# A change to a kernel

A Trainium2 kernel in raw Bass. Each change is traced through the code before it is run; then its result is given, and at the end why.

## The inputs

From the reference program:

~~~python
kernel_name = 'mk_conv_attn_hybrid_d2_conv_nchw256_r4_00a84d'
~~~

The reference program's inputs, by name, type and shape:

~~~text
x: float32 [4, 64, 16, 16]
L0_conv_Wg: float32 [32, 64]
L0_conv_bg: float32 [32]
L0_conv_Wt: float32 [32, 64]
L0_conv_bt: float32 [32]
L0_conv_Wp: float32 [32, 64]
L0_conv_bp: float32 [32]
L0_conv_Wo: float32 [64, 32]
L0_conv_bo: float32 [64]
L1_attn_W_attn: float32 [64, 192]
L1_attn_W_proj: float32 [64, 64]
L1_ffn_Wr: float32 [64, 8]
L1_ffn_br: float32 [8]
L1_ffn_W1: float32 [8, 64, 64]
L1_ffn_b1: float32 [8, 64]
L1_ffn_g1: float32 [8, 64]
L1_ffn_be1: float32 [8, 64]
L1_ffn_m1: float32 [8, 64]
L1_ffn_v1: float32 [8, 64]
L1_ffn_W2: float32 [8, 64, 64]
L1_ffn_b2: float32 [8, 64]
L1_ffn_g2: float32 [8, 64]
L1_ffn_be2: float32 [8, 64]
L1_ffn_m2: float32 [8, 64]
L1_ffn_v2: float32 [8, 64]
L1_ffn_Wo: float32 [8, 64, 64]
L1_ffn_bo: float32 [8, 64]
~~~

## The kernel

This version passes the check below. Parts that the changes do not touch are left out, as marked.

~~~python
from contextlib import ExitStack
import numpy as np
import concourse.bass as bass
from concourse import mybir
F32 = mybir.dt.float32
F32R = mybir.dt.float32r
BF16 = mybir.dt.bfloat16
ALU = mybir.AluOpType
ACT = mybir.ActivationFunctionType
X = mybir.AxisListType.X
P = 128
MASKED = -3.0e38
EPS_LN = 1e-5
EPS_BN = 1e-3
SHAPES = dict(B=4, C=64, CI=32, E=8)
ROWS = {"conv": SHAPES["C"] + 1}
ROLE_THETA, ROLE_PHI, ROLE_Q, ROLE_K = range(4)
PACKS = {
    "conv": (("th4", 256), ("vx", 129), ("g", 65), ("woT", 64)),
    "ident": (("ident", 128), ("roles", 4), ("experts", 8)),
    "attn": (("qk", 256), ("v", 64), ("proj", 64), ("causal", 128), ("bn", 40)),
    "ffn": (("w1", 512), ("w2", 512), ("wo", 256), ("wr", 8), ("br", 8), ("bo", 128)),
}
def columns(pack):
    at, start = {}, 0
    for name, n in PACKS[pack]:
        at[name] = slice(start, start + n)
        start += n
    return at, start
def laid_out(inputs):
    w = {n: np.asarray(inputs[n]) for n in inputs}
    C, CI, E = SHAPES["C"], SHAPES["CI"], SHAPES["E"]
# ... lines 33 to 37 left out
    B, N = w["x"].shape[0], w["x"].shape[2] * w["x"].shape[3]
# ... lines 39 to 83 left out
def conv_attention_moe(nc, a):
    B, C, H, W = a["out"].shape
    N = H * W
    CI, E = SHAPES["CI"], SHAPES["E"]
    NB = N // P
    HEADS, HS = 4, C // 4
    PAIRS = E * C // P
    assert (B, C, N, CI, NB, E, PAIRS) == (4, 64, 256, 32, 2, 8, 4)
    SB = 2
    HW = 2 * HS
    CX = 2 * C + 1
    with ExitStack() as ctx:
        def sb(name, shape, dt=F32):
            return ctx.enter_context(nc.sbuf_tensor(name, shape, dt))
        def ps(name, shape):
            return ctx.enter_context(nc.psum_tensor(name, shape, F32))
        def sem(name):
            return ctx.enter_context(nc.semaphore(name))
# ... lines 102 to 122 left out
        ones_r = sb("ones_r", [P, P], F32R)
# ... lines 124 to 134 left out
        def per_batch(name, shape, dt=F32):
            return [sb(f"{name}{b}", shape, dt) for b in range(B)]
        def two(name, shape, dt=F32):
            return [sb(f"{name}{i}", shape, dt) for i in range(2)] * (B // 2)
        x1 = sb("x1", [C + 1, B, N])
        f_tmp = per_batch("f_tmp", [P, 2, N], F32R)
        th_s = per_batch("th_s", [P, N], F32R)
        ph_s = per_batch("ph_s", [P, N], F32R)
        vx = per_batch("vx", [P, NB, CX])
        m1 = per_batch("m1", [P, NB])
        diag1 = per_batch("diag1", [P, NB, P], F32R)
        p1 = per_batch("p1", [P, NB, N])
# ... lines 147 to 149 left out
        ln = [dict(st=per_batch(f"ln{i}_st", [P, NB, 6]), mv=per_batch(f"ln{i}_mv", [P, NB, 2]),
                   var=per_batch(f"ln{i}_var", [P, NB]), rs=per_batch(f"ln{i}_rs", [P, NB]),
                   xs=per_batch(f"ln{i}_xs", [P, NB, 2, C]))
              for i in range(2)]
# ... lines 154 to 175 left out
        cw = sb("cw", [P, N])
        h2 = sb("h2", [P, PAIRS, B * N])
        o_sb = sb("o_sb", [P, B // SB, N])
        A = ps("A", [P, 3, 512])
        PR = [ps(f"PR{i}", [P, 512]) for i in range(2)]
        Q = [ps(f"Q{i}", [P, 512]) for i in range(2)]
        M = ps("M", [P, 512])
        sums = [A[:, 2, 0:N], PR[0][:, 0:N]]
        pv1 = [Q[(b + 1) % 2][:, 0:NB * (C + 1)].rearrange("p (n c) -> p n c", n=NB) for b in range(B)]
        vps = M[:, 0:NB * C]
        pv2 = M[:, N:2 * N]
        uT = M[:, 0:N]
        yTps = M[0:C, N:2 * N]
        x_in = [sem(f"x_in{i}") for i in range(2)]
        conv_in, ident_in, attn_in, ffn_in, out_done = map(
            sem, ("conv_in", "ident_in", "attn_in", "ffn_in", "out_done"))
        warm_ok = sem("warm_ok")
        filled = sem("filled")
        v_const = sem("v_const")
        vx_w, vxw_ok = sem("vx_w"), sem("vxw_ok")
        bn_step, bn_pow, wr_ok, sel_ok = map(sem, ("bn_step", "bn_pow", "wr_ok", "sel_ok"))
        f_ps, vx_ps, f_rnd, f_split, vx_ok = map(sem, ("f_ps", "vx_ps", "f_rnd", "f_split", "vx_ok"))
        s1_ps, m1_ok, d1_ok, s1t_ps, p1_ok, pv1_ps, r1_ok, t1_ok = map(
            sem, ("s1_ps", "m1_ok", "d1_ok", "s1t_ps", "p1_ok", "pv1_ps", "r1_ok", "t1_ok"))
        for i, l in enumerate(ln):
            for n in ("stats", "aggr", "eps", "pow", "xs", "T", "TT"):
                l["s_" + n] = sem(f"ln{i}_s_{n}")
        q_ps, k_ps, v_ps, q_rnd, k_rnd, k_split, q_ok, k_ok, v_ok = map(
            sem, ("q_ps", "k_ps", "v_ps", "q_rnd", "k_rnd", "k_split", "q_ok", "k_ok", "v_ok"))
        s2a_ps, s2b_ps, m2_ok, d2a_ok, d2b_ok, s2t_ps, p2_ok = map(
            sem, ("s2a_ps", "s2b_ps", "m2_ok", "d2a_ok", "d2b_ok", "s2t_ps", "p2_ok"))
        pv2_ps, u_ok, uT_ps, r2_ok, y2_ok, yT_ps, y_ok, pj_ps, t2_ok = map(
            sem, ("pv2_ps", "u_ok", "uT_ps", "r2_ok", "y2_ok", "yT_ps", "y_ok", "pj_ps", "t2_ok"))
        rows_done = sem("rows_done")
        layer_ps, relu_ok, xsum_ok = map(sem, ("layer_ps", "relu_ok", "xsum_ok"))
        g_ps, g_step, g_exp, g_ok, gT_ps, gT_ok, wb_ps, cw_ps, cw_ok = map(
            sem, ("g_ps", "g_step", "g_exp", "g_ok", "gT_ps", "gT_ok", "wb_ps", "cw_ps", "cw_ok"))
        gated, l3_ps, o_ok = map(sem, ("gated", "l3_ps", "o_ok"))
        STEPS, LAG = 13, 2
        FILL = {"loads": 10, 1: 4, 4: 4, "router": 2}
        def schedule(even, odd):
            for slot in range(STEPS + LAG * (B - 1)):
                for step in (even, odd)[slot % 2]:
                    b = (slot - int(step)) // LAG
                    if 0 <= b < B:
                        yield step, b
        def diagonal(engine, out, m):
            n = m.shape[1]
            return engine.tensor_tensor(out, neg_ident[:, :].unsqueeze(1).to_broadcast([P, n, P]),
                                        m.unsqueeze(2).to_broadcast([P, n, P]), ALU.mult)
        def own_columns(v2_b, start):
            return v2_b[:, :, :, start:start + HS]
        SETS = [(0, 1), (2,), (3,)]
        SET_ENDS = {batches[-1]: s for s, batches in enumerate(SETS[:-1])}
        LAYERS = 2 * PAIRS
        def layer(s, i, q):
            n = LAYERS * s + PAIRS * i + q
            return n, (Q if s == len(SETS) - 1 else PR)[n % 2][:, 0:len(SETS[s]) * N]
        def columns_of(s):
            return slice(SETS[s][0] * N, (SETS[s][-1] + 1) * N)
        block = ctx.enter_context(nc.Block())
        @block.sync
        def _(sp):
            sp.dma_start(x1[:, 0, :], a["x1"][:, 0, :]).then_inc(x_in[0], 16)
            sp.dma_start(x1[:, 1:B, :], a["x1"][:, 1:B, :]).then_inc(x_in[1], 16)
            sp.dma_start(packs["attn"][:, :], a["pack_attn"]).then_inc(attn_in, 16)
            sp.dma_start(packs["ffn"][:, :], a["pack_ffn"]).then_inc(ffn_in, 16)
            ov = a["out"].rearrange("(s t) c h w -> s (t c) (h w)", t=SB)
            for s in range(B // SB):
                sp.wait_ge(o_ok, s + 1)
                sp.dma_start(ov[s], o_sb[:, s, :]).then_inc(out_done, 16)
            sp.wait_ge(out_done, 16 * (B // SB))
        @block.gpsimd
        def _(pool):
            pool.memset(ones_f[:, :], 1.0).then_inc(filled, 1)
            pool.memset(half[:, :], -0.5).then_inc(filled, 1)
            for i in range(2):
                pool.memset(own_columns(v2[i], HS), 1.0).then_inc(filled, 1)
            def root(i, b):
                pool.wait_ge(ln[i]["s_eps"], b + 1)
                pool.tensor_tensor(ln[i]["rs"][b][:, :], ln[i]["var"][b][:, :], half[:, 0:NB],
                                   ALU.pow).then_inc(ln[i]["s_pow"], 1)
            for step, b in schedule(even=(10, 6), odd=(9, 7, 3, 1)):
                if step == 1:
                    if b == 0:
                        pool.wait_ge(v_const, 2)
                        pool.wait_ge(filled, 2)
                    pool.wait_ge(m1_ok, b + 1)
                    diagonal(pool, diag1[b][:, :, :], m1[b][:, :]).then_inc(d1_ok, 1)
                if step == 3:
                    root(0, b)
                if step == 7 and b == 0:
                    pool.wait_ge(bn_step, 1)
                    pool.tensor_tensor(bn_rs[:, :, :].rearrange("p a q -> p (a q)"),
# ... lines 270 to 278 left out
                if step == 10 and 0 < b < B - 1:
                    pool.wait_ge(ln[1]["s_TT"], b + 1)
                    if b > 1:
                        pool.wait_ge(xsum_ok, b - 1)
# ... lines 283 to 286 left out
        def _(act):
            act.dma_start(packs["conv"][:, :], a["pack_conv"]).then_inc(conv_in, 16)
            act.dma_start(packs["ident"][:, :], a["pack_ident"]).then_inc(ident_in, 16)
            def copy(out, in_):
                return act.activation(out, in_, ACT.Copy)
            act.wait_ge(vx_w, 1)
            copy(conv_vx[:, 0:C], Q[1][0:C + 1, 0:C]).then_inc(vxw_ok, 1)
            def relu(s, i, q):
                n, bank = layer(s, i, q)
                out = (h2 if i else h1)[:, q, columns_of(s)]
                act.wait_ge(layer_ps, n + 1)
                act.activation(out, bank, ACT.Relu, bias=bn_c[:, i, q:q + 1],
                               scale=bn_s[:, i, q:q + 1]).then_inc(relu_ok, 1)
            def xT_copy(i, b, out, bank):
                act.wait_ge(ln[i]["s_T"], b + 1)
                copy(out, bank[:, 0:N]).then_inc(ln[i]["s_TT"], 1)
            for step, b in schedule(even=(12, 10, 8, 8.2, 4, 2, 0, 0.1), odd=(11, 7, 5, 5.1, 5.2, 5.3)):
                if step == 0:
                    act.wait_ge(f_ps, b + 1)
                    copy(f_tmp[b][:, :, :], Q[b % 2][:, :].rearrange("p (t n) -> p t n", t=2)).then_inc(f_rnd, 1)
                if step == 0.1:
                    act.wait_ge(vx_ps, b + 1)
                    copy(vx[b][:, :, :], PR[0][:, 0:NB * CX].rearrange("p (n c) -> p n c", n=NB)).then_inc(vx_ok, 1)
                if step == 2:
                    act.wait_ge(s1t_ps, b + 1)
                    act.activation(p1[b][:, :, :], Q[b % 2][:, :].rearrange("p (n i) -> p n i", n=NB),
                                   ACT.Exp).then_inc(p1_ok, 1)
                if step == 4:
                    xT_copy(0, b, xT[b][:, :], PR[1])
                if step == 5:
                    act.wait_ge(v_ps, b + 1)
                    act.wait_ge(filled, 3 + b % 2)
                    if b > 1:
                        act.wait_ge(pv2_ps, b - 1)
                    copy(own_columns(v2[b], 0), vps.rearrange("p (n h d) -> p n h d", n=NB, h=HEADS)).then_inc(v_ok, 1)
                if step == 5.1:
                    if b > 1:
                        act.wait_ge(q_ok, b - 1)
                    act.wait_ge(q_ps, b + 1)
                    copy(qk_tmp[b][:, 0, :], PR[0][:, :]).then_inc(q_rnd, 1)
                if step == 5.2:
                    if b > 1:
                        act.wait_ge(k_ok, b - 1)
                    act.wait_ge(k_ps, b + 1)
                    copy(qk_tmp[b][:, 1, :], PR[1][:, :]).then_inc(k_rnd, 1)
                if step == 5.3:
                    act.wait_ge(k_split, b + 1)
                    copy(k_s[b][:, :, :].rearrange("p g n -> p (g n)"), PR[1][:, :]).then_inc(k_ok, 1)
                if step == 7:
                    if b > 1:
# ... lines 337 to 344 left out
                    copy(u_s[b][:, :], pv2).then_inc(u_ok, 1)
                if step == 8.2:
                    act.wait_ge(yT_ps, b + 1)
                    copy(yT[b][:, :], yTps).then_inc(y_ok, 1)
                if step == 10:
                    xT_copy(1, b, x2T[:, b, :], Q[1])
                if step in (11, 12) and b in SET_ENDS:
                    act.wait_ge(bn_step, 5)
                    for q in range(PAIRS):
                        relu(SET_ENDS[b], step - 11, q)
            last = len(SETS) - 1
            act.wait_ge(g_step, 2)
            act.activation(ge[:, :, :], gl[:, :, :], ACT.Exp).then_inc(g_exp, 1)
            for q in range(PAIRS - 1):
                relu(last, 0, q)
            act.wait_ge(gT_ps, 1)
            copy(gwT[:, :], M[0:2 * E, N:2 * N]).then_inc(gT_ok, 1)
            relu(last, 0, PAIRS - 1)
            relu(last, 1, 0)
            act.wait_ge(cw_ps, 1)
            copy(cw[:, :], M[:, 0:N]).then_inc(cw_ok, 1)
            for q in range(1, PAIRS):
                relu(last, 1, q)
        @block.vector
        def _(v):
            def mul_add(out, in0, scalar, in1):
                return v.scalar_tensor_tensor(out=out, in0=in0, scalar=scalar, in1=in1, op0=ALU.mult, op1=ALU.add)
            v.memset(warm[:, :], 0.0).then_inc(warm_ok, 1)
            v.memset(ones_r[:, :].bitcast(F32), 1.0).then_inc(v_const, 1)
            v.wait_ge(ident_in, 16)
            v.tensor_scalar(neg_ident[:, :], ident, -1.0, None, ALU.mult).then_inc(v_const, 1)
            v.tensor_copy(ident_bf[:, :], ident).then_inc(v_const, 1)
            v.tensor_scalar(minus_hi[:, :], ident, role[ROLE_K], None, ALU.mult).then_inc(v_const, 1)
            def mask_constant():
                v.wait_ge(attn_in, 16)
                v.tensor_copy(causal_bf[:, :], packs["attn.causal"]).then_inc(v_const, 1)
            def norm_parameters(part):
                g, bb, m, var, be = (bn[:, :, j, :] for j in range(5))
                if part == 0:
                    v.wait_ge(attn_in, 16)
                    v.tensor_scalar(bn_var[:, :, :], var, EPS_BN, None, ALU.add).then_inc(bn_step, 1)
                    v.tensor_tensor(bn_d[:, :, :], bb, m, ALU.subtract).then_inc(bn_step, 1)
                    return
# ... lines 388 to 393 left out
            def expert_weights():
                v.wait_ge(ffn_in, 16)
                v.tensor_copy(pair_sel[:, :, :], packs["ident.experts"][0:2 * E, :].unsqueeze(2).to_broadcast([2 * E, E, C]))\
                    .then_inc(sel_ok, 1)
                v.tensor_scalar(wr4[:, :], wr, 1.0 / B, None, ALU.mult).then_inc(wr_ok, 1)
            def layer_norm(i, b, t, ready):
                l = ln[i]
                v.wait_ge(ready, b + 1)
                for n in range(NB):
                    v.bn_stats(l["st"][b][:, n, :], t[:, n, :]).then_inc(l["s_stats"], 1)
                for n in range(NB):
                    v.wait_ge(l["s_stats"], NB * b + n + 1)
                    v.bn_aggr(l["mv"][b][:, n, :], l["st"][b][:, n, :]).then_inc(l["s_aggr"], 1)
                v.wait_ge(l["s_aggr"], NB * (b + 1))
                v.tensor_scalar(l["var"][b][:, :], l["mv"][b][:, :, 1], EPS_LN, None, ALU.add).then_inc(l["s_eps"], 1)
            def normed(i, b, t):
                l = ln[i]
                v.wait_ge(l["s_pow"], b + 1)
                for n in range(NB):
                    v.tensor_scalar(l["xs"][b][:, n, :, :], t[:, n, :].unsqueeze(1).to_broadcast([P, 2, C]),
                                    l["mv"][b][:, n, 0:1], l["rs"][b][:, n:n + 1],
                                    ALU.subtract, ALU.mult).then_inc(l["s_xs"], 1)
            for step, b in schedule(even=(6, 8.1, 6.1, 6.2, 8, 2, 0), odd=(9, 9.1, 7, 5.1, 3, 3.1, 1)):
                if step == 0:
                    v.wait_ge(f_rnd, b + 1)
                    for i, (out, r) in enumerate(((th_s, ROLE_THETA), (ph_s, ROLE_PHI))):
                        mul_add(out[b][:, :], f_tmp[b][:, i, :].bitcast(F32), role[r],
                                Q[b % 2][:, i * N:(i + 1) * N]).then_inc(f_split, 1)
                if step == 1:
                    v.wait_ge(s1_ps, b + 1)
                    v.tensor_reduce(m1[b][:, :], Q[(b + 1) % 2][:, :].rearrange("p (n j) -> p n j", n=NB), X,
                                    ALU.max).then_inc(m1_ok, 1)
                if step == 2 and b == 0:
                    mask_constant()
                    norm_parameters(0)
                if step == 3:
                    v.wait_ge(pv1_ps, b + 1)
                    v.reciprocal(r1[b][:, :], pv1[b][:, :, C]).then_inc(r1_ok, 1)
                    v.wait_ge(r1_ok, b + 1)
                    v.wait_ge(vx_ok, b + 1)
                    for n in range(NB):
                        i = mul_add(t1[b][:, n, :], pv1[b][:, n, 0:C], r1[b][:, n:n + 1], vx[b][:, n, C + 1:CX])
                    i.then_inc(t1_ok, 1)
                    layer_norm(0, b, t1[b], t1_ok)
                if step == 3.1:
# ... lines 439 to 443 left out
                if step == 5.1:
                    v.wait_ge(q_rnd, b + 1)
                    mul_add(q_s[b][:, :, :].rearrange("p g n -> p (g n)"), qk_tmp[b][:, 0, :].bitcast(F32),
                            role[ROLE_Q], PR[0][:, :]).then_inc(q_ok, 1)
                if step == 6:
                    v.wait_ge(s2a_ps, b + 1)
                    v.tensor_reduce(m2[b][:, 0, :], A[:, 0, :].rearrange("p (h j) -> p h j", h=HEADS), X,
                                    ALU.max).then_inc(m2_ok, 1)
                if step == 6.1:
                    v.wait_ge(s2b_ps, 2 * (b + 1))
                    v.tensor_reduce(m2[b][:, 1, :].rearrange("p (g t) -> p t g", t=2),
                                    A[:, 1:3, :].rearrange("p t (g j) -> p t g j", g=2), X,
                                    ALU.max).then_inc(m2_ok, 1)
                if step == 6.2:
                    if b > 1:
# ... lines 459 to 463 left out
                if step == 8.1:
# ... lines 465 to 468 left out
                    v.tensor_tensor(y2[b][:, :, :, :], by_head[:, :, :, 0:HS],
                                    r2[b][:, :, :].unsqueeze(3).to_broadcast([P, NB, HEADS, HS]),
                                    ALU.mult).then_inc(y2_ok, 1)
                if step == 9:
                    v.wait_ge(pj_ps, b + 1)
                    v.tensor_tensor(t2[b][:, :, :], Q[0][:, 0:NB * C].rearrange("p (n c) -> p n c", n=NB),
                                    t1[b][:, :, :], ALU.add).then_inc(t2_ok, 1)
                    layer_norm(1, b, t2[b], t2_ok)
                if step == 9.1:
                    normed(1, b, t2[b])
            v.wait_ge(g_ps, 1)
            logits = M[:, 0:NB * E].rearrange("p (n e) -> p n e", n=NB)
            v.tensor_reduce(gm[:, :], logits, X, ALU.max).then_inc(g_step, 1)
            v.wait_ge(g_step, 1)
            v.tensor_tensor(gl[:, :, :], logits, gm[:, :].unsqueeze(2).to_broadcast([P, NB, E]),
# ... lines 484 to 495 left out
            for s in range(B // SB):
                for q in range(PAIRS):
                    v.wait_ge(relu_ok, layer(len(SETS) - 1 if s else 0, 1, q)[0] + 1)
                    v.wait_ge(wb_ps, q // 2 + 1)
                    h = h2[:, q, SB * N * s:SB * N * (s + 1)].rearrange("p (b n) -> p b n", b=SB)
# ... lines 501 to 508 left out
        def _(pe):
            def mm(out, lhsT, rhs, start=True, stop=True, **k):
                return pe.matmul(out, lhsT, rhs, start=start, stop=stop, **k)
            def keep_busy(step, bank):
                for _ in range(FILL[step]):
                    mm(bank, warm[:, 0:P], warm[:, 0:bank.shape[-1]])
            pe.wait_ge(warm_ok, 1)
            keep_busy("loads", M[:, :])
            pe.wait_ge(conv_in, 16)
            mm(Q[1][0:C + 1, 0:C], conv_g, conv_woT).then_inc(vx_w, 1)
            logits = [M[:, n * E:(n + 1) * E] for n in range(NB)]
            def transposed(i, b, bank):
                pe.wait_ge(ln[i]["s_xs"], NB * (b + 1))
                for n in range(NB):
                    last = pe.transpose(bank[:, n * P:(n + 1) * P],
                                        ln[i]["xs"][b][:, n, :, :].rearrange("p t c -> p (t c)"), ident)
                last.then_inc(ln[i]["s_T"], 1)
            def residual(b):
                pe.wait_ge(t2_ok, b + 1)
                for n in range(NB):
                    side = (b % SB) * C
                    mm(sums[b // SB][side:side + C, n * P:(n + 1) * P], t2[b][:, n, :], ident, start=(n == 0),
                       stop=False)
            def expert_layer(s, i, q):
                n, bank = layer(s, i, q)
                free = 0 if s == len(SETS) - 1 and i == 0 and q < 2 else n - 1
                ready = layer(s, 0, q)[0] + 1 if i else 0
                if max(free, ready) > 0:
                    pe.wait_ge(relu_ok, max(free, ready))
                if i == 0:
                    copy = slice((q % 2) * C, (q % 2) * C + C)
                    last = mm(bank, w1[copy, q * P:(q + 1) * P],
                              x2T[copy, :, :].rearrange("p b n -> p (b n)")[:, columns_of(s)])
                else:
                    last = mm(bank, w2[:, q, :], h1[:, q, columns_of(s)])
                last.then_inc(layer_ps, 1)
            for step, b in schedule(even=(12, 10, 8, 6, 8.1, 4, 8.2, 2, 2.1, 0, 0.1), odd=(11, 9, 7, 7.1, 5, 5.1, 3, 5.2, 1)):
                if step == 0:
                    pe.wait_ge(x_in[min(b, 1)], 16)
                    if b > 0:
                        pe.wait_ge(m1_ok, b)
                    for i in range(2):
                        last = mm(Q[b % 2][:, i * N:(i + 1) * N], conv_th4[:, i, :], x1[:, b, :])
                    last.then_inc(f_ps, 1)
                if step == 0.1:
                    if b == 0:
                        pe.wait_ge(vxw_ok, 1)
                    else:
                        pe.wait_ge(vx_ok, b)
                    if b >= 3:
                        pe.wait_ge(q_ok, b - 2)
                    for n in range(NB):
                        last = mm(PR[0][:, n * CX:(n + 1) * CX], x1[:, b, n * P:(n + 1) * P], conv_vx)
                    last.then_inc(vx_ps, 1)
                if step == 1:
                    if b > 0:
                        pe.wait_ge(p1_ok, b)
                    if b == 0:
                        pe.wait_ge(vxw_ok, 1)
                    keep_busy(step, Q[(b + 1) % 2][:, :])
                    pe.wait_ge(f_split, 2 * (b + 1))
                    for n in range(NB):
                        last = mm(Q[(b + 1) % 2][:, n * N:(n + 1) * N], th_s[b][:, n * P:(n + 1) * P], ph_s[b][:, :])
                    last.then_inc(s1_ps, 1)
                if step == 2:
                    if b > 0:
                        pe.wait_ge(t1_ok, b)
                    for n in range(NB):
                        mm(Q[b % 2][:, n * N:(n + 1) * N], ph_s[b][:, n * P:(n + 1) * P], th_s[b][:, :],
                           start=(n == 0), stop=False)
                if step == 2.1:
                    pe.wait_ge(d1_ok, b + 1)
                    for n in range(NB):
                        last = mm(Q[b % 2][:, n * N:(n + 1) * N], ones_r[:, :],
                                  diag1[b][:, :, :].rearrange("p n i -> p (n i)"), start=False, stop=(n == NB - 1))
                    last.then_inc(s1t_ps, 1)
                if step == 3:
                    if b < B - 1:
                        pe.wait_ge(f_split, 2 * (b + 2))
                    else:
                        pe.wait_ge(t2_ok, 1)
                    pe.wait_ge(p1_ok, b + 1)
                    pe.wait_ge(vx_ok, b + 1)
                    for i in range(NB):
                        for j in range(NB):
                            last = mm(pv1[b][:, i, :], p1[b][:, j, i * P:(i + 1) * P], vx[b][:, j, 0:C + 1],
                                      start=(j == 0), stop=(j == NB - 1))
                    last.then_inc(pv1_ps, 1)
                if step == 4:
                    if b > 0:
                        pe.wait_ge(k_ok, b)
                    if b == 0:
                        pe.wait_ge(ident_in, 16)
                    keep_busy(step, PR[1][:, :])
                    transposed(0, b, PR[1])
                if step == 5:
                    if b > 1:
                        pe.wait_ge(y_ok, b - 1)
                    if b == 0:
                        pe.wait_ge(attn_in, 16)
                    pe.wait_ge(ln[0]["s_TT"], b + 1)
                    for n in range(NB):
                        last = mm(vps[:, n * C:(n + 1) * C], xT[b][0:C, n * P:(n + 1) * P], attn_v)
                    last.then_inc(v_ps, 1)
                if step == 5.1:
                    pe.wait_ge(ln[0]["s_TT"], b + 1)
                    pe.wait_ge(vx_ok, min(b + 3, B))
                    for g in range(2):
                        for i in range(2):
                            copy = slice(i * C, i * C + C)
                            last = mm(PR[i][:, g * N:(g + 1) * N], attn_qk[copy, g * P:(g + 1) * P], xT[b][copy, :],
                                      start=(g == 0), stop=(g == 1))
                            if g == 1:
# ... lines 622 to 628 left out
                def rows(s, h, cols):
                    return s[b][64 * (h % 2):64 * (h % 2) + 64, h // 2, cols]
                def scores(bank, t, g, left, right, left_cols, right_cols, start):
                    return mm(bank[:, g, :], rows(left, 2 * g + t, left_cols), rows(right, 2 * g + t, right_cols),
                              start=start, stop=False)
                def mask(out, left, right, heads, stop):
                    return mm(out, left[:, :], right[:, :].unsqueeze(1).to_broadcast([P, heads, P]), start=False,
                              stop=stop)
                first, second, both = slice(0, P), slice(P, N), slice(0, N)
                if step == 6:
                    if b > 0:
                        pe.wait_ge(p2_ok, 2 * b)
                    else:
                        pe.wait_ge(v_const, 5)
                    pe.wait_ge(q_ok, b + 1)
                    pe.wait_ge(k_ok, b + 1)
                    mixed = A[:, 0, :].rearrange("p (g t j) -> p t g j", g=2, t=2)
                    wide = [A[:, 1 + t, :].rearrange("p (g j) -> p g j", g=2) for t in range(2)]
                    scores(mixed[:, 0, :, :], 0, 0, q_s, k_s, first, first, True)
                    scores(wide[1], 1, 0, q_s, k_s, second, both, True)
                    scores(mixed[:, 0, :, :], 0, 1, q_s, k_s, first, first, False).then_inc(rows_done, 1)
# ... lines 650 to 675 left out
                if step == 7.1:
# ... lines 677 to 679 left out
                    for t in range(2):
                        last = mm(A[:, t, :].rearrange("p (g i) -> p g i", g=2), ones_r[:, :], by_head[:, t, :, :],
                                  start=False)
                        if t == 0:
                            last.then_inc(s2t_ps, 1)
                    mm(A[:, 2, :].rearrange("p (h i) -> p h i", h=HEADS), ones_r[:, :], diag2[b][:, :, 1, :],
                       start=False).then_inc(s2t_ps, 1)
                if step == 8:
                    pe.wait_ge(v_ok, min(b + 2, B))
                    if b > 0:
                        pe.wait_ge(y_ok, b)
                    for k, order in ((0, (0, 2, 1, 3)), (1, (0, 1, 2, 3))):
                        for h in order:
                            bank = 2 if k else h % 2
                            if h < 2:
                                pe.wait_ge(p2_ok, 2 * b + 1 + min(bank, 1))
                            weights = p2[b][:, 2, h * P:(h + 1) * P] if k else \
                                p2[b][:, bank, (h // 2) * N:(h // 2 + 1) * N]
                            last = mm(pv2[HW * h:HW * (h + 1), (second if k else both)], v2[b][:, k, h, :], weights,
                                      start=(k == 0), stop=(k == 1))
                    last.then_inc(pv2_ps, 1)
                    if b == B - 1:
                        for early in range(SB):
                            residual(early)
                if step == 8.1:
                    pe.wait_ge(u_ok, b + 1)
                    for n in range(NB):
                        last = pe.transpose(uT[:, n * P:(n + 1) * P], u_s[b][:, n * P:(n + 1) * P], ident)
                    last.then_inc(uT_ps, 1)
                if step == 8.2:
                    pe.wait_ge(y2_ok, b + 1)
                    for n in range(NB):
                        last = pe.transpose(yTps[:, n * P:(n + 1) * P], y2[b][:, n, :, :].rearrange("p h d -> p (h d)"),
                                            ident)
                    last.then_inc(yT_ps, 1)
                if step == 9:
                    pe.wait_ge(m1_ok, B)
                    if b > 0:
                        pe.wait_ge(t2_ok, b)
                        pe.wait_ge(t1_ok, B)
                    pe.wait_ge(y_ok, b + 1)
                    for n in range(NB):
                        last = mm(Q[0][:, n * C:(n + 1) * C], yT[b][:, n * P:(n + 1) * P], attn_proj)
                    last.then_inc(pj_ps, 1)
                if step == 10:
                    pe.wait_ge(p1_ok, B)
                    if b > 0:
                        pe.wait_ge(ln[1]["s_TT"], b)
                    if b == B - 1:
                        pe.wait_ge(xsum_ok, B - 2)
                        pe.wait_ge(wr_ok, 1)
                        pe.wait_ge(y_ok, B)
                        for n in range(NB):
                            mm(logits[n], xsum[B - 3][0:C, n * P:(n + 1) * P], wr4[0:C, :], start=(n == 0), stop=False)
                            mm(logits[n], ones_f[0:1, :], br, start=False, stop=False)
                    transposed(1, b, Q[1])
                if step in (11, 12) and b in SET_ENDS:
                    if step == 11:
                        pe.wait_ge(q_ok, B)
                        pe.wait_ge(k_ok, B)
                        pe.wait_ge(ln[1]["s_TT"], b + 1)
                        pe.wait_ge(ffn_in, 16)
                    for q in range(PAIRS):
                        expert_layer(SET_ENDS[b], step - 11, q)
            def third_layer(s, q):
                pe.wait_ge(gated, PAIRS * s + q + 1)
                for t in range(SB):
                    b = SB * s + t
                    last = mm(sums[s][t * C:t * C + C, :], wo[:, q, :], h2[:, q, b * N:(b + 1) * N], start=False,
                              stop=(q == PAIRS - 1))
                if q == PAIRS - 1:
                    last.then_inc(l3_ps, 1)
            last_set = len(SETS) - 1
            pe.wait_ge(t2_ok, B)
            keep_busy("router", Q[0][:, :])
            pe.wait_ge(ln[1]["s_TT"], B)
            for n in range(NB):
                last = mm(logits[n], x2T[0:C, B - 1, n * P:(n + 1) * P], wr4[0:C, :], start=False,
# ... lines 758 to 772 left out
            for q in range(PAIRS):
                last = mm(A[:, q // 2, (q % 2) * N:(q % 2 + 1) * N],
                          pair_sel[:, 2 * q:2 * q + 2, :].rearrange("e t c -> e (t c)"), gwT[:, :])
                if q % 2:
                    last.then_inc(wb_ps, 1)
            mm(M[:, 0:N], bo, gwT[:, :].bitcast(F32)).then_inc(cw_ps, 1)
            for q in range(PAIRS):
                expert_layer(last_set, 1, q)
# ... lines 781 to 783 left out
def kernel(**inputs):
# ... lines 785 to 789 left out
    for name, v in laid_out(inputs).items():
        arrays[f"in_{name}_dram"] = v
        args[name] = nc.dram_tensor(f"in_{name}_dram", v.shape, _mybir.dt.from_np(v.dtype), kind="ExternalInput").ap()
    args["out"] = nc.dram_tensor("out_0_dram", inputs["x"].shape, _mybir.dt.float32, kind="ExternalOutput").ap()
# ... lines 794 to 797 left out
~~~

## The check

Each version is built for the chip and then run in the instruction-level simulator with its race detector on. The run must end, and the outputs must be finite and agree with the reference within bounds. A version can fail by a data race, a semaphore race, a deadlock, NaN or inf, wrong values, a read of memory that it has not written, or a refusal by the build. The simulator fills memory that was never written with NaN and refuses most reads of bytes that still belong to an earlier tile.

## Change 1, to the kernel above

~~~diff
--- before.py
+++ after.py
@@ -181,7 +181,7 @@
         Q = [ps(f"Q{i}", [P, 512]) for i in range(2)]
         M = ps("M", [P, 512])
         sums = [A[:, 2, 0:N], PR[0][:, 0:N]]
-        pv1 = [Q[(b + 1) % 2][:, 0:NB * (C + 1)].rearrange("p (n c) -> p n c", n=NB) for b in range(B)]
+        pv1 = [A[:, (b + 1) % 2, 0:NB * (C + 1)].rearrange("p (n c) -> p n c", n=NB) for b in range(B)]
         vps = M[:, 0:NB * C]
         pv2 = M[:, N:2 * N]
         uT = M[:, 0:N]
@@ -211,14 +211,28 @@
         g_ps, g_step, g_exp, g_ok, gT_ps, gT_ok, wb_ps, cw_ps, cw_ok = map(
             sem, ("g_ps", "g_step", "g_exp", "g_ok", "gT_ps", "gT_ok", "wb_ps", "cw_ps", "cw_ok"))
         gated, l3_ps, o_ok = map(sem, ("gated", "l3_ps", "o_ok"))
-        STEPS, LAG = 13, 2
-        FILL = {"loads": 10, 1: 4, 4: 4, "router": 2}
-        def schedule(even, odd):
-            for slot in range(STEPS + LAG * (B - 1)):
-                for step in (even, odd)[slot % 2]:
-                    b = (slot - int(step)) // LAG
-                    if 0 <= b < B:
-                        yield step, b
+        FILL = {"loads": 10, "router": 2}
+        CONV_STEPS = 4
+        ATTN_SLOT = {4: 4, 5: 5, 6: 7, 7: 8, 8: 9, 9: 10, 10: 11}
+        FFN_SLOT = {11.0: 13, 11.1: 14, 12.0: 15, 12.1: 15, 12.2: 15, 12.3: 16,
+                    13.0: 16, 13.1: 16, 14.0: 16, 14.1: 16, 14.2: 17, 14.3: 17}
+        FFN_PIECES = {11.0: (0, 0, (0, 1)), 11.1: (0, 0, (2, 3)),
+                      12.0: (0, 1, (0,)), 12.1: (0, 1, (1,)), 12.2: (0, 1, (2,)), 12.3: (0, 1, (3,)),
+                      13.0: (1, 0, (0, 1)), 13.1: (1, 0, (2, 3)),
+                      14.0: (1, 1, (0,)), 14.1: (1, 1, (1,)), 14.2: (1, 1, (2,)), 14.3: (1, 1, (3,))}
+        SLOTS = 1 + max(FFN_SLOT.values())
+        def slot_of(step, b):
+            if step in FFN_SLOT:
+                return FFN_SLOT[step] if b == 0 else None
+            if step < CONV_STEPS:
+                return int(step) + b
+            return ATTN_SLOT[int(step)] + 2 * b
+        def schedule(*order):
+            for slot in range(SLOTS):
+                for step in order:
+                    for b in range(B):
+                        if slot_of(step, b) == slot:
+                            yield step, b
         def diagonal(engine, out, m):
             n = m.shape[1]
             return engine.tensor_tensor(out, neg_ident[:, :].unsqueeze(1).to_broadcast([P, n, P]),
@@ -226,7 +240,6 @@
         def own_columns(v2_b, start):
             return v2_b[:, :, :, start:start + HS]
         SETS = [(0, 1), (2,), (3,)]
-        SET_ENDS = {batches[-1]: s for s, batches in enumerate(SETS[:-1])}
         LAYERS = 2 * PAIRS
         def layer(s, i, q):
             n = LAYERS * s + PAIRS * i + q
@@ -255,7 +268,7 @@
                 pool.wait_ge(ln[i]["s_eps"], b + 1)
                 pool.tensor_tensor(ln[i]["rs"][b][:, :], ln[i]["var"][b][:, :], half[:, 0:NB],
                                    ALU.pow).then_inc(ln[i]["s_pow"], 1)
-            for step, b in schedule(even=(10, 6), odd=(9, 7, 3, 1)):
+            for step, b in schedule(9, 6, 10, 7, 3, 1):
                 if step == 1:
                     if b == 0:
                         pool.wait_ge(v_const, 2)
@@ -300,7 +313,8 @@
             def xT_copy(i, b, out, bank):
                 act.wait_ge(ln[i]["s_T"], b + 1)
                 copy(out, bank[:, 0:N]).then_inc(ln[i]["s_TT"], 1)
-            for step, b in schedule(even=(12, 10, 8, 8.2, 4, 2, 0, 0.1), odd=(11, 7, 5, 5.1, 5.2, 5.3)):
+            for step, b in schedule(10, 8, 12.0, 0, 2, 0.1, 5.1, 5.2, 8.2, 12.1, 12.2, 5, 5.3, 11.0, 7, 11.1, 12.3,
+                                    13.0, 13.1, 14.0, 14.1, 4, 14.2, 14.3):
                 if step == 0:
                     act.wait_ge(f_ps, b + 1)
                     copy(f_tmp[b][:, :, :], Q[b % 2][:, :].rearrange("p (t n) -> p t n", t=2)).then_inc(f_rnd, 1)
@@ -309,7 +323,7 @@
                     copy(vx[b][:, :, :], PR[0][:, 0:NB * CX].rearrange("p (n c) -> p n c", n=NB)).then_inc(vx_ok, 1)
                 if step == 2:
                     act.wait_ge(s1t_ps, b + 1)
-                    act.activation(p1[b][:, :, :], Q[b % 2][:, :].rearrange("p (n i) -> p n i", n=NB),
+                    act.activation(p1[b][:, :, :], Q[(b + 1) % 2][:, :].rearrange("p (n i) -> p n i", n=NB),
                                    ACT.Exp).then_inc(p1_ok, 1)
                 if step == 4:
                     xT_copy(0, b, xT[b][:, :], PR[1])
@@ -348,10 +362,11 @@
                     copy(yT[b][:, :], yTps).then_inc(y_ok, 1)
                 if step == 10:
                     xT_copy(1, b, x2T[:, b, :], Q[1])
-                if step in (11, 12) and b in SET_ENDS:
+                if step in FFN_PIECES:
+                    s, i, pairs = FFN_PIECES[step]
                     act.wait_ge(bn_step, 5)
-                    for q in range(PAIRS):
-                        relu(SET_ENDS[b], step - 11, q)
+                    for q in pairs:
+                        relu(s, i, q)
             last = len(SETS) - 1
             act.wait_ge(g_step, 2)
             act.activation(ge[:, :, :], gl[:, :, :], ACT.Exp).then_inc(g_exp, 1)
@@ -413,7 +428,7 @@
                     v.tensor_scalar(l["xs"][b][:, n, :, :], t[:, n, :].unsqueeze(1).to_broadcast([P, 2, C]),
                                     l["mv"][b][:, n, 0:1], l["rs"][b][:, n:n + 1],
                                     ALU.subtract, ALU.mult).then_inc(l["s_xs"], 1)
-            for step, b in schedule(even=(6, 8.1, 6.1, 6.2, 8, 2, 0), odd=(9, 9.1, 7, 5.1, 3, 3.1, 1)):
+            for step, b in schedule(9, 9.1, 6, 8.1, 6.1, 6.2, 3, 1, 0, 5.1, 3.1, 8, 7, 2):
                 if step == 0:
                     v.wait_ge(f_rnd, b + 1)
                     for i, (out, r) in enumerate(((th_s, ROLE_THETA), (ph_s, ROLE_PHI))):
@@ -421,7 +436,7 @@
                                 Q[b % 2][:, i * N:(i + 1) * N]).then_inc(f_split, 1)
                 if step == 1:
                     v.wait_ge(s1_ps, b + 1)
-                    v.tensor_reduce(m1[b][:, :], Q[(b + 1) % 2][:, :].rearrange("p (n j) -> p n j", n=NB), X,
+                    v.tensor_reduce(m1[b][:, :], A[:, b % 2, :].rearrange("p (n j) -> p n j", n=NB), X,
                                     ALU.max).then_inc(m1_ok, 1)
                 if step == 2 and b == 0:
                     mask_constant()
@@ -542,11 +557,16 @@
                 else:
                     last = mm(bank, w2[:, q, :], h1[:, q, columns_of(s)])
                 last.then_inc(layer_ps, 1)
-            for step, b in schedule(even=(12, 10, 8, 6, 8.1, 4, 8.2, 2, 2.1, 0, 0.1), odd=(11, 9, 7, 7.1, 5, 5.1, 3, 5.2, 1)):
+            for step, b in schedule(10, 8, 12.0, 6, 8.1, 12.1, 3, 0, 2, 2.1, 5.1, 8.2, 12.2, 5, 5.2, 11.0, 7, 7.1, 9, 11.1, 12.3,
+                                    13.0, 13.1, 14.0, 14.1, 1, 0.1, 4, 14.2, 14.3):
                 if step == 0:
                     pe.wait_ge(x_in[min(b, 1)], 16)
-                    if b > 0:
-                        pe.wait_ge(m1_ok, b)
+                    if b == 1:
+                        pe.wait_ge(vxw_ok, 1)
+                    if b > 1:
+                        pe.wait_ge(f_split, 2 * (b - 1))
+                    if b > 2:
+                        pe.wait_ge(p1_ok, b - 2)
                     for i in range(2):
                         last = mm(Q[b % 2][:, i * N:(i + 1) * N], conv_th4[:, i, :], x1[:, b, :])
                     last.then_inc(f_ps, 1)
@@ -555,38 +575,35 @@
                         pe.wait_ge(vxw_ok, 1)
                     else:
                         pe.wait_ge(vx_ok, b)
-                    if b >= 3:
-                        pe.wait_ge(q_ok, b - 2)
                     for n in range(NB):
                         last = mm(PR[0][:, n * CX:(n + 1) * CX], x1[:, b, n * P:(n + 1) * P], conv_vx)
                     last.then_inc(vx_ps, 1)
                 if step == 1:
-                    if b > 0:
-                        pe.wait_ge(p1_ok, b)
-                    if b == 0:
-                        pe.wait_ge(vxw_ok, 1)
-                    keep_busy(step, Q[(b + 1) % 2][:, :])
+                    if b > 1:
+                        pe.wait_ge(m1_ok, b - 1)
+                    if b > 2:
+                        pe.wait_ge(t1_ok, b - 2)
                     pe.wait_ge(f_split, 2 * (b + 1))
                     for n in range(NB):
-                        last = mm(Q[(b + 1) % 2][:, n * N:(n + 1) * N], th_s[b][:, n * P:(n + 1) * P], ph_s[b][:, :])
+                        last = mm(A[:, b % 2, n * N:(n + 1) * N], th_s[b][:, n * P:(n + 1) * P], ph_s[b][:, :])
                     last.then_inc(s1_ps, 1)
                 if step == 2:
-                    if b > 0:
-                        pe.wait_ge(t1_ok, b)
+                    pe.wait_ge(f_split, 2 * min(b + 2, B))
+                    if b > 1:
+                        pe.wait_ge(p1_ok, b - 1)
                     for n in range(NB):
-                        mm(Q[b % 2][:, n * N:(n + 1) * N], ph_s[b][:, n * P:(n + 1) * P], th_s[b][:, :],
+                        mm(Q[(b + 1) % 2][:, n * N:(n + 1) * N], ph_s[b][:, n * P:(n + 1) * P], th_s[b][:, :],
                            start=(n == 0), stop=False)
                 if step == 2.1:
                     pe.wait_ge(d1_ok, b + 1)
                     for n in range(NB):
-                        last = mm(Q[b % 2][:, n * N:(n + 1) * N], ones_r[:, :],
+                        last = mm(Q[(b + 1) % 2][:, n * N:(n + 1) * N], ones_r[:, :],
                                   diag1[b][:, :, :].rearrange("p n i -> p (n i)"), start=False, stop=(n == NB - 1))
                     last.then_inc(s1t_ps, 1)
                 if step == 3:
-                    if b < B - 1:
-                        pe.wait_ge(f_split, 2 * (b + 2))
-                    else:
-                        pe.wait_ge(t2_ok, 1)
+                    pe.wait_ge(m1_ok, min(b + 2, B))
+                    if b > 2:
+                        pe.wait_ge(t1_ok, b - 1)
                     pe.wait_ge(p1_ok, b + 1)
                     pe.wait_ge(vx_ok, b + 1)
                     for i in range(NB):
@@ -599,20 +616,20 @@
                         pe.wait_ge(k_ok, b)
                     if b == 0:
                         pe.wait_ge(ident_in, 16)
-                    keep_busy(step, PR[1][:, :])
                     transposed(0, b, PR[1])
                 if step == 5:
                     if b > 1:
-                        pe.wait_ge(y_ok, b - 1)
-                    if b == 0:
-                        pe.wait_ge(attn_in, 16)
-                    pe.wait_ge(ln[0]["s_TT"], b + 1)
+                        pe.wait_ge(y2_ok, b - 1)
                     for n in range(NB):
                         last = mm(vps[:, n * C:(n + 1) * C], xT[b][0:C, n * P:(n + 1) * P], attn_v)
                     last.then_inc(v_ps, 1)
                 if step == 5.1:
+                    if b == 0:
+                        pe.wait_ge(attn_in, 16)
+                        pe.wait_ge(vx_ok, B)
+                    else:
+                        pe.wait_ge(q_ok, b)
                     pe.wait_ge(ln[0]["s_TT"], b + 1)
-                    pe.wait_ge(vx_ok, min(b + 3, B))
                     for g in range(2):
                         for i in range(2):
                             copy = slice(i * C, i * C + C)
@@ -640,6 +657,7 @@
                         pe.wait_ge(p2_ok, 2 * b)
                     else:
                         pe.wait_ge(v_const, 5)
+                        pe.wait_ge(t1_ok, B)
                     pe.wait_ge(q_ok, b + 1)
                     pe.wait_ge(k_ok, b + 1)
                     mixed = A[:, 0, :].rearrange("p (g t j) -> p t g j", g=2, t=2)
@@ -685,7 +703,7 @@
                     mm(A[:, 2, :].rearrange("p (h i) -> p h i", h=HEADS), ones_r[:, :], diag2[b][:, :, 1, :],
                        start=False).then_inc(s2t_ps, 1)
                 if step == 8:
-                    pe.wait_ge(v_ok, min(b + 2, B))
+                    pe.wait_ge(v_ok, b + 1)
                     if b > 0:
                         pe.wait_ge(y_ok, b)
                     for k, order in ((0, (0, 2, 1, 3)), (1, (0, 1, 2, 3))):
@@ -703,6 +721,7 @@
                             residual(early)
                 if step == 8.1:
                     pe.wait_ge(u_ok, b + 1)
+                    pe.wait_ge(v_ok, min(b + 2, B))
                     for n in range(NB):
                         last = pe.transpose(uT[:, n * P:(n + 1) * P], u_s[b][:, n * P:(n + 1) * P], ident)
                     last.then_inc(uT_ps, 1)
@@ -713,10 +732,9 @@
                                             ident)
                     last.then_inc(yT_ps, 1)
                 if step == 9:
-                    pe.wait_ge(m1_ok, B)
+                    pe.wait_ge(p1_ok, B)
                     if b > 0:
                         pe.wait_ge(t2_ok, b)
-                        pe.wait_ge(t1_ok, B)
                     pe.wait_ge(y_ok, b + 1)
                     for n in range(NB):
                         last = mm(Q[0][:, n * C:(n + 1) * C], yT[b][:, n * P:(n + 1) * P], attn_proj)
@@ -733,14 +751,15 @@
                             mm(logits[n], xsum[B - 3][0:C, n * P:(n + 1) * P], wr4[0:C, :], start=(n == 0), stop=False)
                             mm(logits[n], ones_f[0:1, :], br, start=False, stop=False)
                     transposed(1, b, Q[1])
-                if step in (11, 12) and b in SET_ENDS:
-                    if step == 11:
+                if step in FFN_PIECES:
+                    s, i, pairs = FFN_PIECES[step]
+                    if i == 0:
                         pe.wait_ge(q_ok, B)
                         pe.wait_ge(k_ok, B)
-                        pe.wait_ge(ln[1]["s_TT"], b + 1)
+                        pe.wait_ge(ln[1]["s_TT"], SETS[s][-1] + 1)
                         pe.wait_ge(ffn_in, 16)
-                    for q in range(PAIRS):
-                        expert_layer(SET_ENDS[b], step - 11, q)
+                    for q in pairs:
+                        expert_layer(s, i, q)
             def third_layer(s, q):
                 pe.wait_ge(gated, PAIRS * s + q + 1)
                 for t in range(SB):
~~~

### Trace

1. Hunks in order.
- `pv1[b]` moves from `Q[(b+1)%2]` to bank `A[:, (b+1)%2]`, 130 columns.
- `schedule` is rewritten: conv steps at slot step+b; steps 4 to 10 at slots 4, 5, 7, 8, 9, 10, 11 plus 2b; FFN pieces at slots 13 to 17. `FILL` loses keys 1 and 4.
- `SET_ENDS` removed.
- Pool: new order.
- ACT: new order; Exp reads `Q[(b+1)%2]`; relu by pieces.
- DVE: new order; the `m1` reduce reads `A[:, b%2]`.
- PE: new order; step 0 waits replaced; step 0.1 loses `q_ok`; step 1 writes `A[:, b%2]`; steps 2 and 2.1 write `Q[(b+1)%2]`; step 3 waits replaced; `keep_busy` dropped in steps 1 and 4; waits altered in steps 5, 5.1, 6, 8, 8.1, 9; FFN by pieces.

2. PE order by hand, step(b).
- Slot 0: 0(0), 0.1(0). Slot 1: 0(1), 1(0), 0.1(1).
- Slot 2: 0(2), 2(0), 2.1(0), 1(1), 0.1(2).
- Slot 3: 3(0), 0(3), 2(1), 2.1(1), 1(2), 0.1(3).
- Slot 4: 3(1), 2(2), 2.1(2), 1(3), 4(0).
- Slot 5: 3(2), 2(3), 2.1(3), 5.1(0), 5(0), 5.2(0).
- Slot 6: 3(3), 4(1). Slot 7: 6(0), 5.1(1), 5(1), 5.2(1). Slot 8: 7(0), 7.1(0), 4(2).
- Slot 9: 8(0), 6(1), 8.1(0), 5.1(2), 8.2(0), 5(2).
- DVE: 0(0); 1(0), 0(1); 1(1), 0(2), 2(0); 3(0), 1(2), 0(3), 3.1(0); 3(1), 1(3), 3.1(1); 3(2), 5.1(0), 3.1(2); 3(3), 3.1(3).

3. The Q banks in the conv phase.
- 0(1) writes Q1, last read by the ACT copy into `conv_vx`; `pe.wait_ge(vxw_ok, 1)` covers it.
- 0(2) writes Q0 after `f_split` 2, which itself followed `f_rnd` 1.
- 2(0) writes Q1 after `f_split` 4, the end of batch 1's reads. DVE 0(1) needs only PE 0(1) and 1(0), both earlier, so the wait is met.
- 0(3) writes Q1 after `f_split` 4 and `p1_ok` 1, the Exp of batch 0.
- 2(1) writes Q0 after `f_split` 6; 2(2) writes Q1 after `f_split` 8 and `p1_ok` 1; 2(3) writes Q0 after `p1_ok` 2. Each earlier reader is named.

4. Banks A0 and A1: scores of step 1. 1(0) writes A0, 1(1) writes A1, both first uses. 1(2) writes A0 after `m1_ok` 1. 1(3) writes A1, which holds `pv1[0]`; `pe.wait_ge(t1_ok, b - 2)` is `t1_ok` 1, carried by the last `mul_add` of DVE 3(0). Both writes are ordered behind their readers.

5. Banks A0 and A1: `pv1` of step 3. The new waits are `pe.wait_ge(m1_ok, min(b + 2, B))` and, for `b > 2`, `pe.wait_ge(t1_ok, b - 1)`.
- 3(0) writes A1 after `m1_ok` 2, the reduce of batch 1 from A1.
- 3(1) writes A0 after `m1_ok` 3, the reduce of batch 2 from A0.
- 3(3) writes A0, holding `pv1[1]`, after `t1_ok` 2.
- 3(2) writes A1 with no `t1_ok` wait of its own. Is `pv1[0]` still being read? PE 1(3), earlier in the stream, blocked on `t1_ok` 1, and the batch 3 scores in A1 are released by `m1_ok` 4. DVE 1(3) needs `s1_ps` 4 from slot 4, so the wait is reachable. Closed by those two lines.

6. PR0. 0.1(b) waits `vx_ok` b; 0.1(3) is in slot 3, before any q projection, so the removed `q_ok` wait guarded nothing in this order. 5.1(0) waits `vx_ok` 4, later trips wait `q_ok` b, whose DVE read follows `q_rnd`.

7. PR1. 5.1(b) writes it after `s_TT` b+1, the ACT copy out of it. 4(b) waits `k_ok` b; ACT 5.3(0) is in slot 5, before PE 4(1) in slot 6. `k_split` is incremented in lines left out.

8. Bank M, step 5. `vps` is columns 0 to 127, `uT` 0 to 255, `pv2` and `yTps` 256 to 511, all one bank. The Trainium skill, page "PSUM — Partial Sum Buffer", states that two engines on one bank and quadrant collide even on disjoint columns. Step 5 loses `attn_in` and `s_TT`; 5.1(b) now precedes it on PE and carries both. Its wait changes from `y_ok` b-1 to `pe.wait_ge(y2_ok, b - 1)`. For b=0 and 1 M has no pending reader except the copy of `vps` by ACT 5(0) before PE 5(1): is that ordered? ACT order in slot 5 is 2(3), 5.1(0), 5.2(0), 5(0), 5.3(0). PE 4(1) waits `k_ok` 1, incremented by ACT 5.3(0), issued after 5(0) on a FIFO queue. No `v_ok` wait exists there, and the passing code had the same chain with 5 first; this rests on ACT queue order and is left as possible only.

9. Step 5 for b=2, slot 9. PE runs 8.2(0) two places before: `pe.wait_ge(y2_ok, b + 1)`, transposes into `yTps`, `last.then_inc(yT_ps, 1)`. ACT 8.2(0) then does `act.wait_ge(yT_ps, b + 1)` and `copy(yT[b][:, :], yTps).then_inc(y_ok, 1)`, reading M partitions 0 to 63, columns 256 to 511. PE goes straight to 5(2): its only wait is `y2_ok` 1, already met by 8.2(0). It then writes `vps`, M partitions 0 to 127, columns 0 to 127. Does any wait on `y_ok` lie between? 12.2 exists only in slot 15; `y_ok` is first awaited by 9(0) in slot 10. None does. The matmul write and the ACT read share bank M in quadrants 0 and 1, both released by the same transposes, with no semaphore between them. The removed `pe.wait_ge(y_ok, b - 1)` was the line that ordered them. The same pair recurs in slot 11: 8.2(1) then 5(3).

10. Is slot 9 reached? 6(0) waits `t1_ok` 4 (DVE slot 6) and `v_const` 5 (DVE slot 2). 8(0) waits `v_ok` 1. 8.1(0) waits `u_ok` 1 (ACT 8(0), first in slot 9) and `v_ok` 2 (ACT slot 7). 6(1) waits `p2_ok` 2 from ACT slot 8. 5.1(2) waits `s_TT` 3 from ACT 4(2), slot 8. 8.2(0) needs DVE 8.1(0), after DVE 6(1), which needs PE 6(1), earlier. Pool 3(b) precedes 1(b+2); each of its waits comes from an earlier DVE position. No cycle shows in the printed lines; parts of steps 5.2, 6, 7 and 8.1 are left out.

11. Later places. 9(0) writes Q0 after `p1_ok` 4. FFN pieces issue n = 0 to 15 in rising order on PE and on ACT; 11.0 in slot 13 follows 5.1(3) in slot 11 and waits `q_ok` 4, `k_ok` 4 and `s_TT` 2 from 10(1), first in slot 13. 13.0 needs `s_TT` 3 from slot 15. No new buffers are added and all operands stay on engines that may reach PSUM.

12. Weighing. The conv phase closes on printed waits. The pair in step 9, PE writing `vps` while ACT reads `yTps` in bank M, is unordered on every schedule and is met in slot 9, with no deadlock visible before it. The step 8 pair is only possible and is of the same kind. The forecast is a PSUM bank conflict reported as a data race.

Verdict before the run: it fails with a data race (chance of passing: 10 in 100).

### Result

The version failed with a data race.

~~~text
PsumBankConflict: PSUM bank conflict (core 0): Activation READ(M) and the earlier PE WRITE(M) both use PSUM bank 7, partitions 0-31, and nothing orders them: the earlier instruction is PE instruction #141 and engine Activation is only synchronized with PE instructions through #139.
Prior Instruction I-787 :  PE Matmult out=[dt.float32@M_set+64:[[512, 128], [1, 64]]] in=[dt.float32@pack_attn_set+256:[[552, 64], [1, 64]], dt.float32@xT2_set+128:[[256, 64], [1, 128]]] start_tensor_calc=True stop_tensor_calc=True tile_size=(64, 128) tile_position=(0, 0)  update:S[v_ps]++1
Current Instruction I-177 : ACT Activation wait:S[yT_ps]>=1 out=[dt.float32@yT0_set:[[256, 64], [1, 256]]] in=[dt.float32@M_set+256:[[512, 64], [1, 256]], 0, 1, 0] func=ActivationFunctionType.Copy  update:S[y_ok]++1
~~~

## Trying a fix

Step 9 found this fault. PE #141, I-787, is the second `vps` matmul of `5(2)`, reading `xT2`; I-177 is ACT `8.2(0)`, copying `yTps` into `yT0` after `yT_ps` 1, which covers PE only through #139. `5(b)` must wait for `y_ok` b-1, also in `5(3)`.

~~~diff
--- before.py
+++ after.py
@@ -620,5 +620,5 @@
                 if step == 5:
                     if b > 1:
-                        pe.wait_ge(y2_ok, b - 1)
+                        pe.wait_ge(y_ok, b - 1)
                     for n in range(NB):
                         last = mm(vps[:, n * C:(n + 1) * C], xT[b][0:C, n * P:(n + 1) * P], attn_v)
~~~

`y_ok` comes after the ACT read of M, and through `yT_ps` also after `y2_ok`, so nothing is lost. The new risk is a deadlock: ACT `8.2(0)` stands behind `5.1(2)` and `5.2(2)`, fed by PE `5.1(2)`, which precedes `5(2)`; slot 11 repeats this. Step 8 keeps its order against the `vps` copies through `p2_ok`, likely raised by ACT step 7. A second fault in left-out lines or late slots remains possible, but passing is more likely. Chance of passing: 80 in 100.

The patched version passed the check.

The run confirms that waiting for `y_ok` orders step 5 behind the `yTps` copy, including `5(3)`, and that no deadlock or second reported fault remained; the patched version was not run on a chip. It cures the fault. It takes back one line and gives up the overlap of the `vps` matmuls with that copy. The forecast guessed that ACT step 7 raises `p2_ok`, from left-out lines.

## Why change 1 failed

The rule is the one that step 8 takes from the Trainium skill page "PSUM — Partial Sum Buffer": accesses by two engines to one bank and quadrant collide when they overlap in time, even on disjoint columns, so something must order them. In the original kernel `pe.wait_ge(y_ok, b - 1)` held step 5 until the `yTps` copy had finished.

By that page, a chip raises `PSUM_COLLISION` and can return wrong data to the reader when the accesses overlap in time (not run).

The trace in hindsight. Step 9 decided it, naming the pair and the removed `y_ok` wait. Its "two places before" counts the 12.2 entry, which is idle in slot 9, so 5(2) follows 8.2(0) directly. Step 2's slot 9 list omits the closing 5.2(2).

Step 8's doubt about 5(1) against ACT's copy of batch 0 drew no report, either in the failing run or in the patched version, which has no `v_ok` wait there either. That settles the checker only.

Steps 7 and 10 rested on left-out lines; the patched version ran to the end. The slot 11 recurrence in step 9 was not run unpatched, because the failing run stopped at the first pair.

To carry over. When a schedule is reordered and a PE wait is swapped for another semaphore, list every view of the PSUM bank being written and check that each earlier access by another engine to a quadrant being written, including one on other columns, is ordered before the write, by the new wait or by a chain of other waits. A wait for a count that an earlier PE step already waited for orders nothing new.
